# Two-layer hybrid block: linear attention, then recurrent mixing, with routed experts

A Trainium2 kernel in raw Bass, and a series of changes to it. Each change is traced through the code, then its result is given.

The kernel runs two layers over 32 tiles of 128 tokens, in eight groups of four tiles. In each layer it mixes the tokens, routes every token to one of the experts, and Pool sends the rows to a sorted DRAM array by indirect DMA. The expert phase then walks ST = 39 slots: SP loads `xs`, DVE normalises, PE transposes and multiplies, ACT and DVE apply the ReLU, DVE adds the result and Pool scatters it. Routing of the last two batches ends inside the first slots of that phase. Each engine has its own instruction stream, and semaphore counts, kept per layer as `AS` and `BS` or continued across layers, order all shared buffers and PSUM banks.

## The inputs

The reference program's inputs, by name, type and shape:

~~~text
L0_attn_a_x: float32 [4, 1024, 128]
L0_attn_a_W_q: float32 [128, 64]
L0_attn_a_W_k: float32 [128, 64]
L0_attn_a_W_v: float32 [128, 64]
L0_attn_a_W_o: float32 [64, 128]
L0_attn_b_time_decay: float32 [128]
L0_attn_b_time_mix_k: float32 [128]
L0_attn_b_time_mix_v: float32 [128]
L0_attn_b_time_mix_r: float32 [128]
L0_attn_b_Wk: float32 [128, 128]
L0_attn_b_Wv: float32 [128, 128]
L0_attn_b_Wr: float32 [128, 128]
L0_attn_b_Wo: float32 [128, 128]
L0_ffn_router_W: float32 [128, 8]
L0_ffn_router_b: float32 [8]
L0_ffn_W1: float32 [8, 128, 512]
L0_ffn_b1: float32 [8, 512]
L0_ffn_W2: float32 [8, 512, 128]
L0_ffn_b2: float32 [8, 128]
~~~

## The kernel

This version passes the check below. Parts that the changes do not touch are left out, as marked.

~~~python
from contextlib import ExitStack
import concourse.bass as bass
from concourse import mybir
ALU = mybir.AluOpType
ACT = mybir.ActivationFunctionType
F32 = mybir.dt.float32
BF16 = mybir.dt.bfloat16
I32 = mybir.dt.int32
AX_X = mybir.AxisListType.X
P = 128
GT = 4
EPS = 1e-5
ROUND = 16582912.0
NB = 3
ND = 16
NW = 4
RW = 132
RSTD = P
MEAN = P + 1
GATE = P + 2
IDC = P + 3
NOWHERE = 65536
NORM_BATCHES = [[0], [1], [2, 3], [4, 5], [6, 7]]
MIX_NORM_BATCHES = [[0], [1], [2], [3], [4], [5], [6, 7]]
ROUTE_BATCHES = [[g] for g in range(8)]
STAGES = [(3, 9), (6, 12), (7, 18)]
CHOOSE_AT, COUNT_AT, PLACE_AT, TABLE_AT = 3, 5, 5, 7
TABLE_STEPS = (3, 1, 2)
ALL, WIDE = 9, 13
def after(eng, sem, n):
    if n > 0:
        eng.wait_ge(sem, n)
def batch_of(batches, g):
    return next(b for b, groups in enumerate(batches) if g in groups)
def batch_ending(batches, g):
    return next((b for b, groups in enumerate(batches) if groups[-1] == g), None)
def hybrid_block(nc, x, w_q, w_k, w_v, w_o, time_decay, mix_v, mix_r, rw_v, rw_r, rw_o,
                 router_w, router_b, w1b, w2, b2, out):
    B, T, D = x.shape
    H = w_q.shape[1]
    E, _, W1C = w1b.shape
    DF = w2.shape[1]
    assert D == P and 2 * H == P
    TOK = B * T
    NT = TOK // P
    NG = NT // GT
    assert T // P // GT == 2
    assert NORM_BATCHES[-1][-1] == ROUTE_BATCHES[-1][-1] == NG - 1
    C = DF // P
    ST = NT + E - 1
    GW = GT * P
    YC = P + 1 + E
    VC = H + E
    KC = VC + H
    LASTB = len(ROUTE_BATCHES) - 1
    LASTG = NG - 1
# ... lines 57 to 60 left out
    CAP = TOK + P
    CAPT = CAP // P
    SPARE = E - 1
    SR = E * CAP + SPARE * P
    x_tok = x.rearrange("b t d -> (b t) d")
    out_tok = out.rearrange("b t d -> (b t) d")
    sorted_rows = [nc.dram_tensor(f"sorted{l}", [SR, RW], F32).ap() for l in range(2)]
    sorted_tiles = [a.rearrange("(n p) w -> n p w", p=P) for a in sorted_rows]
    x_mid = nc.dram_tensor("x_mid", [TOK, D], F32).ap()
    x_src = [x_tok, x_mid]
    x_new = [x_mid, out_tok]
    with ExitStack() as ctx:
        def sb(name, shape, dt=F32):
            return ctx.enter_context(nc.sbuf_tensor(name, shape, dt))
        def sem(name):
            return ctx.enter_context(nc.semaphore(name))
        def psum(name, shape):
            return ctx.enter_context(nc.psum_tensor(name, shape, F32))
# ... lines 79 to 151 left out
        le = sb("le", [P, NT, E])
        sm = sb("sm", [P, NT])
        rv = sb("rv", [P, NT, E])
        top = sb("top", [P, NT])
        oh = sb("oh", [P, NT, E], BF16)
        posb = [sb(f"posb{b}", [P, GT * len(groups) + 1, E]) for b, groups in enumerate(ROUTE_BATCHES)]
        pick = sb("pick", [P, NT, E])
        place = sb("place", [P, NT], I32)
        ntile = sb("ntile", [1, len(STAGES), 2, E])
        gone = sb("gone", [1, len(STAGES), E + 1])
        behind = sb("behind", [1, len(STAGES), E])
        cumt = sb("cumt", [1, len(STAGES), E])
        jump = sb("jump", [1, len(STAGES), E])
        cover = sb("cover", [1, len(STAGES), E + 1])
        taken = sb("taken", [1, len(STAGES), E])
        past = sb("past", [1, ST, E])
        prod = sb("prod", [1, ST, E])
        skip = sb("skip", [1, ST])
        ends = sb("ends", [1, E], I32)
        etab = sb("etab", [1, ST], I32)
        rtab = sb("rtab", [1, ST], I32)
        pad = sb("pad", [P, RW])
        pad16 = sb("pad16", [16, P // 16, RW])
        xs = [sb(f"xs{b}", [P, RW]) for b in range(ND)]
        xsn = [sb(f"xsn{b}", [P, D]) for b in range(NB)]
        xsT = [sb(f"xsT{b}", [P, P]) for b in range(NB)]
        w1all = sb("w1all", [P, E, W1C])
        w1s = [sb(f"w1s{b}", [P, W1C]) for b in range(NW)]
        hT = [sb(f"hT{b}", [P, C, P]) for b in range(NB)]
        ys = [sb(f"ys{b}", [P, D]) for b in range(ND)]
        s_const = sem("s_const")
        s_memset = sem("s_memset")
        s_zeroed = sem("s_zeroed")
        s_wattn = sem("s_wattn")
        s_wo = sem("s_wo")
# ... lines 187 to 194 left out
        BOTH = "st1 rs1 xn xT xTe st2 ve2 rs2 lead oh pos posb place xnew lgs".split()
        AS = {n: sem(f"a_{n}") for n in BOTH + ("qkp vp rel v phi z zq kvT kv scores am upd state o oe y "
                                                "dmax rden lold lnew").split()}
        BS = {n: sem(f"b_{n}") for n in BOTH + "xnd scan mix sig vm x2T x2Te logits lnew".split()}
        s_le = [sem(f"s_le{l}") for l in range(2)]
        s_gate = [sem(f"s_gate{l}") for l in range(2)]
        s_route = [sem(f"s_route{l}") for l in range(2)]
        s_table = [sem(f"s_table{l}") for l in range(2)]
        s_etab = [sem(f"s_etab{l}") for l in range(2)]
        s_ends = [sem(f"s_ends{l}") for l in range(2)]
        s_gone = [sem(f"s_gone{l}") for l in range(2)]
        s_pad = sem("s_pad")
        s_spare = sem("s_spare")
        s_fill = [sem(f"s_fill{l}") for l in range(2)]
        s_sent = [[sem(f"s_sent{l}{s}") for s in range(len(STAGES))] for l in range(2)]
        s_xs = [sem(f"s_xs{b}") for b in range(ND)]
        s_w1all = sem("s_w1all")
        s_w1 = sem("s_w1")
        s_sct = [sem(f"s_sct{b}") for b in range(ND)]
        s_xsn = sem("s_xsn")
        s_xsT = sem("s_xsT")
        s_xsTe = sem("s_xsTe")
        s_hA = sem("s_hA")
        s_hD = sem("s_hD")
        s_rA = sem("s_rA")
        s_rD = sem("s_rD")
        s_pre = sem("s_pre")
        s_ye = sem("s_ye")
        s_ys = sem("s_ys")
        def stage_of_batch(b):
            return next(s for s, (last, _) in enumerate(STAGES) if b <= last)
        def stage_slots(s):
            first = sum(n for _, n in STAGES[:s])
            return range(first, first + STAGES[s][1])
        def stage_of_slot(i):
            return next(s for s in range(len(STAGES)) if i in stage_slots(s))
        def rows_of_stage(s):
            return GT * sum(len(groups) for b, groups in enumerate(ROUTE_BATCHES) if stage_of_batch(b) == s)
        def tiles(g):
            return slice(g * GT, (g + 1) * GT)
        def span(groups):
            return slice(groups[0] * GT, (groups[-1] + 1) * GT)
        def val(t):
            return rows[:, t, 0:D]
        def column(c, t):
            return rows[:, t, c:c + 1].rearrange("p t o -> p (t o)")
        def per_tile(a, n):
            return a.unsqueeze(2).to_broadcast([P, n, E])
        def dmas(l, i, nbuf):
            return 16 * (l * len(range(i % nbuf, ST, nbuf)) + i // nbuf + 1)
        def ring_total(l, b, nbuf):
            return 16 * l * len(range(b, ST, nbuf))
        def in_16(a):
            return a.rearrange("(p r) w -> p r w", p=16)
        def on_act(i):
            return C if i < ALL else C // 2 + 1 if i < WIDE else C // 2
        def shared(l, i):
            return l * (ST - ALL) + max(0, i + 1 - ALL)
        def entry(eng, name, table, i, last):
            r = eng.alloc_register(name)
            eng.reg_load(r, table[0:1, i:i + 1])
            return eng.snap(r, donate=True, min_val=0, max_val=last)
        def opens_stage(i):
            return i == stage_slots(stage_of_slot(i))[0]
        def x2_bank(g):
            return bank[1] if g == LASTG else bank[3]
        def fill_rows(eng, l, e):
            r = entry(eng, f"end_{l}_{e}", ends, e, E * CAP - P)
            eng.dma_start(in_16(sorted_rows[l][bass.ds(r, P), :]), pad16[:]).then_inc(s_fill[l], 16)
        block = ctx.enter_context(nc.Block())
        @block.sync
        def _(sp):
            def load_x(l, g):
                src = x_src[l].rearrange("(n p) d -> p n d", p=P)
                sp.dma_start(rows[:, tiles(g), 0:D], src[:, tiles(g), :]).then_inc(s_x_in[g], 16)
# ... lines 270 to 274 left out
            for l in range(2):
# ... lines 276 to 302 left out
                for s in range(len(STAGES)):
# ... lines 304 to 309 left out
                    sp.wait_ge(s_etab[l], 2 * (s + 1))
                    sp.wait_ge(s_sent[l][s], 16 * (rows_of_stage(s) + (l == 0 and s == 0)))
                    for i in stage_slots(s):
                        load_xs(l, i)
# ... lines 314 to 316 left out
        def _(pool):
            nc.gpsimd.memset(neg_half[:], -0.5)
            nc.gpsimd.memset(ident[:], 0.0)
            nc.gpsimd.memset(center[:], -1.0 / P)
            nc.gpsimd.memset(ones_col[:], 1.0).then_inc(s_memset, 1)
            pool.wait_ge(s_memset, 1)
            nc.gpsimd.affine_select(out=ident[:], in_=ident[:], compare_op=ALU.not_equal, fill=1.0, base=0,
                                    pattern=[[-1, P]], channel_multiplier=1)
            nc.gpsimd.affine_select(out=center[:], in_=center[:], compare_op=ALU.not_equal, fill=1.0 - 1.0 / P,
                                    base=0, pattern=[[-1, P]], channel_multiplier=1).then_inc(s_const, 1)
            def late_constants():
                nc.gpsimd.memset(causal[:], 1.0)
                nc.gpsimd.memset(before[:], 1.0)
                nc.gpsimd.memset(ones_bf[:], 1.0)
                nc.gpsimd.memset(pad[:, 0:IDC], 0.0)
                nc.gpsimd.memset(pad[:, IDC:IDC + 1].bitcast(I32), NOWHERE)
                nc.gpsimd.memset(pad16[:, :, 0:IDC], 0.0)
                nc.gpsimd.memset(pad16[:, :, IDC:IDC + 1].bitcast(I32), NOWHERE).then_inc(s_pad, 1)
                pool.wait_ge(s_pad, 1)
                nc.gpsimd.affine_select(out=causal[:], in_=causal[:], compare_op=ALU.is_ge, fill=0.0, base=0,
                                        pattern=[[1, P]], channel_multiplier=-1)
                nc.gpsimd.affine_select(out=before[:], in_=before[:], compare_op=ALU.is_gt, fill=0.0, base=0,
                                        pattern=[[1, P]], channel_multiplier=-1)
                nc.gpsimd.iota(rev8[:], pattern=[[-1, E]], base=E, channel_multiplier=0,
                               allow_small_or_imprecise_dtypes=True)
                nc.gpsimd.iota(cap8[:], pattern=[[CAP, E]], base=0, channel_multiplier=0,
                               allow_small_or_imprecise_dtypes=True)
                nc.gpsimd.iota(capt8[:], pattern=[[CAPT, E]], base=0, channel_multiplier=0,
                               allow_small_or_imprecise_dtypes=True)
                for s, (_, slots) in enumerate(STAGES):
                    first = stage_slots(s)[0]
                    nc.gpsimd.iota(slot_i[:, first:first + slots], pattern=[[1, slots]], base=0,
                                   channel_multiplier=0, allow_small_or_imprecise_dtypes=True)
                nc.gpsimd.iota(column(IDC, slice(0, NT)).bitcast(I32), pattern=[[P, NT]], base=0,
                               channel_multiplier=1).then_inc(s_const, 1)
            def scales(S, b):
                groups = (MIX_NORM_BATCHES if S is BS else NORM_BATCHES)[b]
                t = span(groups)
                n = GT * len(groups)
                pool.wait_ge(S["st1"], 2 * (groups[-1] + 1))
                if S is BS:
                    nc.gpsimd.tensor_scalar(nmean1[:, t], mv1[:, t, 0], -1.0, None, ALU.mult)
                nc.gpsimd.tensor_scalar(veps1[:, t], mv1[:, t, 1], EPS, None, ALU.add).then_inc(S["rs1"], 1)
                pool.wait_ge(S["rs1"], 3 * b + 1)
                nc.gpsimd.tensor_tensor(rstd1[:, t], veps1[:, t], neg_half[:, 0:n], ALU.pow).then_inc(S["rs1"], 1)
                pool.wait_ge(S["rs1"], 3 * b + 2)
                if S is AS:
                    nc.gpsimd.tensor_tensor(std1[:, t], veps1[:, t], rstd1[:, t], ALU.mult).then_inc(S["rs1"], 1)
                else:
                    nc.gpsimd.tensor_tensor(nmr1[:, t], nmean1[:, t], rstd1[:, t], ALU.mult).then_inc(S["rs1"], 1)
            def row_scales(S, b):
                groups = ROUTE_BATCHES[b]
                t = span(groups)
                n = GT * len(groups)
                pool.wait_ge(S["ve2"], b + 1)
                nc.gpsimd.tensor_tensor(column(RSTD, t), veps2[:, t], neg_half[:, 0:n], ALU.pow).then_inc(S["rs2"], 1)
            def z_dot_q(g):
                p = g % 2
                pool.wait_ge(AS["z"], g + 1)
                pool.wait_ge(AS["phi"], g + 1)
                after(pool, AS["y"], g - 1)
                nc.gpsimd.tensor_tensor(op[p][0:H, :], zT[p][:], qk[p][0:H, :], ALU.mult).then_inc(AS["zq"], 1)
            def old_logits(g):
                pool.wait_ge(AS["kv"], g + 1)
                pool.wait_ge(AS["rs1"], 3 * (batch_of(NORM_BATCHES, g) + 1))
                nc.gpsimd.tensor_tensor(lold[:, tiles(g)], kv[g % 2][:, :, H:VC], per_tile(std1[:, tiles(g)], GT),
                                        ALU.mult).then_inc(AS["lold"], 1)
            def rows_ready(l, S, g):
                b = batch_of(ROUTE_BATCHES, g)
                pool.wait_ge(S["xnew"], g + 1)
                pool.wait_ge(S["rs2"], b + 1)
                pool.wait_ge(s_gate[l], 2 * (b + 1))
                pool.wait_ge(S["place"], b + 1)
            def send_tile(l, t):
                b = batch_of(ROUTE_BATCHES, t // GT)
                pool.indirect_dma_start(sorted_rows[l], bass.IndirectOffsetOnAxis(ap=place[:, t:t + 1], axis=0),
                                        rows[:, t, :], None).then_inc(s_sent[l][stage_of_batch(b)], 16)
            def send(l, S, g, half=None):
                if half != 1:
                    rows_ready(l, S, g)
                for t in range(g * GT + (GT // 2 if half == 1 else 0), (g + 1) * GT - (GT // 2 if half == 0 else 0)):
                    send_tile(l, t)
            def scatter(l, i):
                b = i % ND
                pool.wait_ge(s_ys, l * ST + i + 1)
                pool.indirect_dma_start(x_new[l], bass.IndirectOffsetOnAxis(ap=xs[b][:, IDC:IDC + 1].bitcast(I32),
                                                                            axis=0),
                                        ys[b][:], None, bounds_check=last_token, oob_is_err=False
                                        ).then_inc(s_sct[b], 16)
            def experts(l):
                for i in range(ST):
                    scatter(l, i)
                    if i == PLACE_AT:
                        for g in ROUTE_BATCHES[LASTB]:
                            send(l, (AS, BS)[l], g)
            def first_indirect():
                pool.indirect_dma_start(x_new[0], bass.IndirectOffsetOnAxis(ap=pad[:, IDC:IDC + 1].bitcast(I32), axis=0),
                                        pad[:, 0:P], None, bounds_check=last_token, oob_is_err=False
                                        ).then_inc(s_sent[0][0], 16)
            r_last = pool.alloc_register("last_token")
            pool.reg_mov(r_last, TOK - 1)
            last_token = pool.snap(r_last, min_val=0, max_val=TOK - 1)
            scales(AS, 0)
            scales(AS, 1)
            late_constants()
            for b in range(2, len(NORM_BATCHES) - 1):
                scales(AS, b)
            first_indirect()
            for k in range(NG + 1):
                if k == 2:
                    scales(AS, len(NORM_BATCHES) - 1)
                after(pool, AS["oh"], k - 2)
                if 0 <= k - 1 < NG:
                    z_dot_q(k - 1)
                if k == NG:
                    send(0, AS, k - 4, 1)
                if k - 2 >= 0:
                    old_logits(k - 2)
                    row_scales(AS, k - 2)
                if 4 <= k < NG:
                    send(0, AS, k - 4, 1)
                if k - 3 >= 0:
                    send(0, AS, k - 3, 0)
            send(0, AS, LASTG - 2, 1)
            old_logits(LASTG)
            send(0, AS, LASTG - 1, 0)
            row_scales(AS, LASTB)
            send(0, AS, LASTG - 1, 1)
            experts(0)
            for b in range(5):
                scales(BS, b)
            for k in range(NG + 1):
                if 0 <= k - 1 < LASTB:
                    row_scales(BS, k - 1)
                if k == 1:
                    scales(BS, 5)
                if k == 3:
                    scales(BS, 6)
                if k == NG:
                    send(1, BS, k - 2, 0)
                    row_scales(BS, LASTB)
                    send(1, BS, k - 2, 1)
                elif k - 2 >= 0:
                    send(1, BS, k - 2)
            experts(1)
        @block.scalar
        def _(act):
            act.dma_start(wraw[:, 0:H], w_q).then_inc(s_wattn, 16)
            act.dma_start(wraw[:, H:2 * H], w_k).then_inc(s_wattn, 16)
            act.dma_start(wraw[:, 2 * H:3 * H], w_v).then_inc(s_wattn, 16)
            act.dma_start(wraw[:, 3 * H:3 * H + E], router_w).then_inc(s_wattn, 16)
            def fetch_table(function):
                act.wait_ge(s_memset, 1)
                nc.scalar.activation(unread[:], neg_half[:], function)
            def norm(S, g):
                p = g % 2
                b = batch_of(MIX_NORM_BATCHES if S is BS else NORM_BATCHES, g)
                act.wait_ge(S["rs1"], 3 * b + (2 if S is AS else 3))
                after(act, S["xT"], g - 1)
                for j in range(GT // 2 if S is BS and g == 0 else GT):
                    t = g * GT + j
                    if S is AS:
                        last = nc.scalar.activation(xn[p][:, j], val(t), ACT.Copy, scale=rstd1[:, t:t + 1])
                    else:
                        last = nc.scalar.activation(xn[p][:, j], val(t), ACT.Identity, bias=nmr1[:, t:t + 1],
                                                    scale=rstd1[:, t:t + 1])
                last.then_inc(S["xn"], 1)
            def evac_xT(S, g, read):
                act.wait_ge(S["xT"], g + 1)
                after(act, S[read], g - 1)
                nc.scalar.copy(xnT[g % 2][:], bank[0][:]).then_inc(S["xTe"], 1)
            def lexp(l, S, b):
                t = span(ROUTE_BATCHES[b])
                act.wait_ge(S["lead"], b + 1)
                nc.scalar.activation(le[:, t], ld[:, t], ACT.Exp).then_inc(s_le[l], 1)
            def row_veps(S, b):
                t = span(ROUTE_BATCHES[b])
                act.wait_ge(S["st2"], 2 * (ROUTE_BATCHES[b][-1] + 1))
                nc.scalar.activation(veps2[:, t], column(GATE, t), ACT.Copy, bias=EPS).then_inc(S["ve2"], 1)
            def phi_parts(g):
# ... lines 497 to 500 left out
            def evac_v(g):
                act.wait_ge(AS["vp"], g + 1)
                after(act, AS["kvT"], g - 1)
                nc.scalar.copy(vT[g % 2][:], bank[2][0:VC, :]).then_inc(AS["v"], 1)
# ... lines 505 to 511 left out
            def evac_o(g):
                act.wait_ge(AS["o"], g + 1)
                after(act, AS["y"], g - 1)
                nc.scalar.copy(op[g % 2][H:P, :], bank[5][H:P, :]).then_inc(AS["oe"], 1)
            def turned_weights():
                act.wait_ge(s_wc_pe, 2)
                nc.scalar.copy(woT[:], bank[3][:, 0:H]).then_inc(s_wc_act, 1)
            def router_weights():
                act.wait_ge(s_wc_pe, 3)
                nc.scalar.copy(wox[H:P, D + 1:YC], bank[3][H:P, H:H + E]).then_inc(s_wc_act, 1)
# ... lines 522 to 567 left out
            def mix_slot(k):
# ... lines 569 to 577 left out
                if k == 0:
                    gates_of_mix(0)
                if k == LASTG:
                    copy_w1(1, 0)
                    copy_w1(1, 1)
# ... lines 583 to 585 left out
                if k - 1 >= 0:
                    row_veps(BS, k - 1)
                if k - 2 >= 0:
                    lexp(1, BS, k - 2)
                if k - 1 >= 0:
                    evac_x2T(k - 1)
            def experts(l):
                def evac_xs(i):
                    act.wait_ge(s_xsT, l * ST + i + 1)
                    nc.scalar.copy(xsT[i % NB][:], bank[0][:, 0:P]).then_inc(s_xsTe, 1)
                def relu(i):
                    act.wait_ge(s_hA, l * ST + i + 1)
                    for c in range(on_act(i)):
                        last = nc.scalar.activation(hT[i % NB][:, c], bank[2 + i % 2][:, c * P:(c + 1) * P], ACT.Relu,
                                                    bias=w1s[i % NW][:, DF + c:DF + c + 1])
                    last.then_inc(s_rA, 1)
                evac_xs(0)
                if l == 0:
                    copy_w1(0, 1)
                evac_xs(1)
                relu(0)
                if l == 1:
                    evac_x2T(LASTG)
                copy_w1(l, 2)
                for i in range(ST):
                    if i + 2 < ST:
                        evac_xs(i + 2)
                    if i + 1 < ST:
                        relu(i + 1)
                    if i == 0:
                        lexp(l, (AS, BS)[l], LASTB - 1)
                    if i == l:
                        row_veps((AS, BS)[l], LASTB)
                    if i == CHOOSE_AT + 1:
                        lexp(l, (AS, BS)[l], LASTB)
                    if i + 3 < ST:
                        copy_w1(l, i + 3)
            fetch_table(ACT.Exp)
            norm(AS, 0)
            act.wait_ge(s_wc_pe, 1)
            nc.scalar.copy(wc[:], bank[1][:, 0:3 * H + E]).then_inc(s_wc_act, 1)
            evac_xT(AS, 0, "vp")
            norm(AS, 1)
            for k in range(NG + 1):
# ... lines 630 to 643 left out
        def _(dve):
            def moments(S, w, g):
                done = S[("st1", "st2")[w - 1]]
                stats = (stats1, stats2)[w - 1]
                for t in range(g * GT, (g + 1) * GT):
                    last = nc.vector.bn_stats(stats[:, t], val(t))
                last.then_inc(done, 1)
                dve.wait_ge(done, 2 * g + 1)
                for t in range(g * GT, (g + 1) * GT):
                    to = mv1[:, t] if w == 1 else rows[:, t, MEAN:MEAN + 2]
                    last = nc.vector.bn_aggr(to, stats[:, t])
                last.then_inc(done, 1)
            def first_moments(l, g):
                dve.wait_ge(s_x_in[g], 16 * (l + 1))
                moments((AS, BS)[l], 1, g)
            def choose(l, S, b, half=None):
                t = span(ROUTE_BATCHES[b])
                n = GT * len(ROUTE_BATCHES[b])
# ... lines 662 to 672 left out
            def logits_of(l, S, b, t, n, step):
                dve.wait_ge(S["rs2"], b + 1)
                if l == 0:
                    dve.wait_ge(AS["lold"], ROUTE_BATCHES[b][-1] + 1)
                    step(nc.vector.tensor_tensor(lsum[:, t], lnew[:, t], lold[:, t], ALU.add))
                    sums = lsum[:, t]
# ... lines 679 to 681 left out
                else:
                    dve.wait_ge(S["logits"], ROUTE_BATCHES[b][-1] + 1)
                    sums = bank[6][:, 0:n * E].rearrange("p (j e) -> p j e", e=E)
                nc.vector.tensor_tensor(ls[:, t], sums, per_tile(column(RSTD, t), n), ALU.mult
# ... lines 686 to 690 left out
            def argmax_of(S, b, t, n, rev, step):
# ... lines 692 to 697 left out
                nc.vector.tensor_tensor(oh[:, t], rev, per_tile(top[:, t], n), ALU.is_equal).then_inc(S["oh"], 1)
            def placed(l, S, b):
                t = span(ROUTE_BATCHES[b])
                n = GT * len(ROUTE_BATCHES[b])
                counts = bank[1] if b >= LASTB - 1 else (attn_counts, bank[7])[l]
                dve.wait_ge(S["pos"], b + 1)
                so_far = cap8[:] if b == 0 else posb[b - 1][:, GT * len(ROUTE_BATCHES[b - 1])]
                nc.vector.tensor_tensor(posb[b][:], counts[:, 0:(n + 1) * E].rearrange("p (j e) -> p j e", e=E),
                                        so_far.unsqueeze(1).to_broadcast([P, n + 1, E]), ALU.add
                                        ).then_inc(S["posb"], 1)
                dve.wait_ge(S["posb"], 2 * b + 1)
                nc.vector.tensor_tensor(pick[:, t], posb[b][:, 0:n], oh[:, t], ALU.mult).then_inc(S["posb"], 1)
                dve.wait_ge(s_le[l], b + 1)
                nc.vector.tensor_reduce(sm[:, t], le[:, t], AX_X, ALU.add).then_inc(s_gate[l], 1)
                dve.wait_ge(S["posb"], 2 * b + 2)
                with nc.allow_low_precision(reason="whole numbers below 2**24"):
                    nc.vector.tensor_reduce(place[:, t], pick[:, t], AX_X, ALU.add).then_inc(S["place"], 1)
                dve.wait_ge(s_gate[l], 2 * b + 1)
                nc.vector.reciprocal(column(GATE, t), sm[:, t]).then_inc(s_gate[l], 1)
                if b == LASTB:
                    nc.vector.tensor_copy(ends[:], posb[b][0:1, n]).then_inc(s_ends[l], 1)
            outs = pair6[:, :, 0:2 * YC].rearrange("p b (j c) -> p b j c", c=YC)
            def by_bank(a):
                return a.rearrange("p (b j) -> p b j", b=2)
# ... lines 722 to 728 left out
            def add_attention(g):
# ... lines 730 to 734 left out
                for j in range(GT):
                    v = val(g * GT + j)
                    last = nc.vector.scalar_tensor_tensor(out=v, in0=outs[:, j // 2, j % 2, 0:D],
                                                          scalar=rden[:, g * GT + j:g * GT + j + 1], in1=v,
                                                          op0=ALU.mult, op1=ALU.add)
                last.then_inc(AS["xnew"], 1)
            def mask_scores(g):
                dve.wait_ge(AS["scores"], g + 1)
# ... lines 743 to 768 left out
            def attn_slot(k):
# ... lines 770 to 777 left out
                if 0 <= k - 2:
                    dve.wait_ge(AS["xnew"], k - 1)
                    moments(AS, 2, k - 2)
                if 0 <= k - 1 < LASTG:
# ... lines 782 to 814 left out
            def add_mix(g):
# ... lines 816 to 823 left out
                v = rows[:, tiles(g), 0:D]
                nc.vector.tensor_tensor(v, v, tm[:], ALU.add).then_inc(BS["xnew"], 1)
            def mix_slot(k):
                if 0 <= k - 1:
# ... lines 828 to 832 left out
                if 0 <= k - 1:
                    dve.wait_ge(BS["xnew"], k)
                    moments(BS, 2, k - 1)
                if k + 1 < NG:
# ... lines 837 to 846 left out
                if k == LASTG - 1:
                    slot_table(1, 0, (0, 1, 2))
            def keep_logits():
                dve.wait_ge(BS["logits"], NG)
                nc.vector.tensor_copy(lnew[:, tiles(LASTG)], bank[5][:, 0:GT * E].rearrange("p (j e) -> p j e", e=E)
                                      ).then_inc(BS["lnew"], 1)
# ... lines 853 to 856 left out
            def slot_table(l, s, parts):
# ... lines 858 to 866 left out
                def per_slot(a):
                    return a.unsqueeze(1).to_broadcast([1, count, E])
# ... lines 869 to 879 left out
                if 1 in parts:
# ... lines 881 to 886 left out
                    with nc.allow_low_precision(reason="whole numbers below 2**24"):
                        nc.vector.tensor_reduce(etab[:, i], past[:, i, 0:E - 1], AX_X, ALU.add).then_inc(s_etab[l], 1)
                if 2 in parts:
                    step(nc.vector.tensor_tensor(prod[:, i], past[:, i], per_slot(jump[:, s]), ALU.mult))
# ... lines 891 to 893 left out
                if 3 in parts:
# ... lines 895 to 898 left out
                    else:
                        step(nc.vector.tensor_tensor(taken[:, s], cover[:, s, 1:E + 1], cover[:, s, 0:E], ALU.subtract))
                        step(nc.vector.tensor_tensor(gone[:, s + 1, 0:E], taken[:, s], gone[:, s, 0:E], ALU.add))
                    nc.vector.tensor_scalar(behind[:, s + 1], gone[:, s + 1, 1:E + 1], float(CAPT), None, ALU.add
                                            ).then_inc(s_gone[l], 1)
                    dve.wait_ge(s_gone[l], s + 1)
# ... lines 905 to 910 left out
                    return
                dve.wait_ge(s_setup_dve, 2)
                for w in range(2):
                    src = (bank[6][:, 0:P], bank[7][:, P:2 * P])[w]
                    share = (0.5, 1.0)[w]
                    nc.vector.tensor_scalar(wx[:, w], src, vec[:, 1 + w:2 + w], share, ALU.mult, ALU.mult)
                    last = nc.vector.tensor_scalar(wp[:, w], src, mix_c[:, w:w + 1], share, ALU.mult, ALU.mult)
                last.then_inc(s_setup_dve, 1)
            def experts(l):
                def norm_rows(i):
                    b = i % ND
                    dve.wait_ge(s_xs[b], dmas(l, i, ND))
                    if i == NB:
                        dve.wait_ge(s_xsT, l * ST + 1)
                    nc.vector.tensor_scalar(xsn[i % NB][:], xs[b][:, 0:D], xs[b][:, MEAN:MEAN + 1],
                                            xs[b][:, RSTD:RSTD + 1], ALU.subtract, ALU.mult).then_inc(s_xsn, 1)
                def hidden(i):
                    b = i % ND
                    e = entry(dve, f"b2_{l}_{i}", etab, i, E - 1)
                    if i == 0:
                        dve.wait_ge(s_xsn, l * ST + 1)
                    else:
                        dve.wait_ge(s_pre, l * ST + i)
                    nc.vector.scalar_tensor_tensor(out=xs[b][:, 0:D],
                                                   in0=b2b[:, bass.ds(e, 1), :].rearrange("p o d -> p (o d)"),
                                                   scalar=xs[b][:, GATE:GATE + 1], in1=xs[b][:, 0:D],
                                                   op0=ALU.mult, op1=ALU.add).then_inc(s_pre, 1)
                    if on_act(i) == C:
                        return
                    dve.wait_ge(s_hD, shared(l, i))
                    for c in range(on_act(i), C):
                        f = (c - on_act(i)) * P
                        last = nc.vector.tensor_scalar(hT[i % NB][:, c], bank[4 + i % 2][:, f:f + P],
                                                       w1s[i % NW][:, DF + c:DF + c + 1], 0.0, ALU.add,
                                                       ALU.max)
                    last.then_inc(s_rD, 1)
                def add_y(i):
                    b = i % ND
                    dve.wait_ge(s_ye, l * ST + i + 1)
                    if i == ST - 1:
                        dve.wait_ge(s_pre, l * ST + i + 1)
                    nc.vector.scalar_tensor_tensor(out=ys[b][:], in0=bank[6 + i % 2][:, 0:P],
                                                   scalar=xs[b][:, GATE:GATE + 1], in1=xs[b][:, 0:D],
                                                   op0=ALU.mult, op1=ALU.add).then_inc(s_ys, 1)
                S = (AS, BS)[l]
                final = len(STAGES) - 1
                dve.wait_ge(s_w2, 16 * (1 + E))
                if l == 0:
                    denominators(LASTG)
                    add_attention(LASTG)
                    norm_rows(0)
                else:
                    norm_rows(0)
                    add_mix(LASTG)
                norm_rows(1)
                hidden(0)
                norm_rows(2)
                choose(l, S, LASTB - 1)
                for i in range(ST):
                    if i + 3 < ST:
                        norm_rows(i + 3)
                    if i + 1 < ST:
                        hidden(i + 1)
                    if i == 0 and l == 0:
                        dve.wait_ge(S["xnew"], NG)
                        moments(S, 2, LASTG)
                        placed(l, S, LASTB - 1)
                    add_y(i)
                    if i == 0 and l == 1:
                        keep_logits()
                        placed(l, S, LASTB - 1)
                        dve.wait_ge(S["xnew"], NG)
                        moments(S, 2, LASTG)
                    if i == 1:
                        slot_table(l, 0, (3,))
                        slot_table(l, 1, (0,))
                    if i == 2:
                        slot_table(l, 1, (1, 2))
                    if i == TABLE_AT - 1:
                        slot_table(l, 1, (3,))
                    if i == CHOOSE_AT:
                        choose(l, S, LASTB, 0)
                    if i == CHOOSE_AT + 1:
                        choose(l, S, LASTB, 1)
                    if i == PLACE_AT:
                        placed(l, S, LASTB)
                    if TABLE_AT <= i < TABLE_AT + 3:
                        slot_table(l, final, (i - TABLE_AT,))
# ... lines 999 to 1023 left out
        def _(pe):
            def weights():
                pe.wait_ge(s_const, 1)
                pe.wait_ge(s_wattn, 16 * 4)
                nc.tensor.matmul(bank[1][:, 0:3 * H + E], center[:], wraw[:], start=True, stop=True
                                 ).then_inc(s_wc_pe, 1)
            def turn_output_weights():
                pe.wait_ge(s_wo, 16 * 3)
                nc.tensor.transpose(bank[3][:, 0:H], wo_lo[:], ident[0:H, 0:H]).then_inc(s_wc_pe, 1)
# ... lines 1033 to 1036 left out
            def transpose_x(S, g):
# ... lines 1038 to 1043 left out
                last.then_inc(S["xT"], 1)
            def count(S, b, to):
                t = span(ROUTE_BATCHES[b])
                n = GT * len(ROUTE_BATCHES[b])
                pe.wait_ge(S["oh"], b + 1)
                after(pe, S["posb"], 2 * b - 1)
                nc.tensor.matmul(to[:, 0:n * E], before[:], oh[:, t].rearrange("p j e -> p (j e)"), start=True,
                                 stop=False, skip_group_check=True)
                for j in range(n):
                    o = oh[:, t.start + j:t.start + j + 1].to_broadcast([P, n - j, E])
                    last = nc.tensor.matmul(to[:, E * (j + 1):E * (n + 1)].rearrange("p (i e) -> p i e", e=E),
                                            ones_bf[:], o, start=False, stop=(j == n - 1), skip_group_check=True)
                last.then_inc(S["pos"], 1)
# ... lines 1057 to 1133 left out
            def warm_up(n):
                pe.wait_ge(s_const, 1)
                for _ in range(n):
                    nc.tensor.matmul(bank[4][:, 0:P], ident[:], ident[:], start=True, stop=True)
            def keep_clock(n):
                for _ in range(n):
                    nc.tensor.matmul(bank[0][:], ident[:], w2s[:, 0].rearrange("f c d -> f (c d)"), start=True, stop=True)
            def attn_slot(k):
# ... lines 1142 to 1159 left out
                if 3 <= k < NG:
                    pe.wait_ge(AS["xnew"], k - 1)
                    count(AS, k - 3, attn_counts)
                if 0 <= k - 1:
# ... lines 1164 to 1166 left out
                if k == NG:
                    pe.wait_ge(AS["xnew"], k - 1)
                    count(AS, k - 3, attn_counts)
                if k < NG:
                    project_v(k)
            def mix_to(g, j):
                return mix_pair[g % 2][:, j // 2, 2 * P * (j % 2):2 * P * (j % 2 + 1)]
# ... lines 1174 to 1188 left out
            def transpose_x2(g):
                pe.wait_ge(BS["xnew"], g + 1)
                after(pe, BS["x2Te"], g)
                for j in range(GT):
                    last = nc.tensor.transpose(x2_bank(g)[:, j * P:(j + 1) * P], val(g * GT + j), ident[:])
                last.then_inc(BS["x2T"], 1)
            def logits(g):
                pe.wait_ge(BS["x2Te"], g + 1)
                to = bank[5] if g == LASTG else bank[6]
                if g < LASTG:
                    after(pe, BS["lgs"], g)
                for j in range(GT):
                    last = nc.tensor.matmul(to[:, E * j:E * (j + 1)],
                                            x2T[g % 2][:, j * P:(j + 1) * P], wc[:, 3 * H:3 * H + E],
                                            start=True, stop=True)
                last.then_inc(BS["logits"], 1)
            def mix_slot(k):
                if k == 0:
# ... lines 1207 to 1227 left out
            def setup_product():
                pe.wait_ge(s_setup_dve, 1)
                nc.tensor.matmul(bank[6][:, 0:P], rwv[:], rwoT[:], start=True, stop=True).then_inc(s_setup_pe, 1)
            def experts(l):
                S = (AS, BS)[l]
                def turn(i):
                    pe.wait_ge(s_xsn, l * ST + i + 1)
                    nc.tensor.transpose(bank[0][:, 0:P], xsn[i % NB][:], ident[:]).then_inc(s_xsT, 1)
                def first(i):
                    pe.wait_ge(s_xsTe, l * ST + i + 1)
# ... lines 1238 to 1246 left out
                def second(i):
                    if opens_stage(i):
                        pe.wait_ge(s_etab[l], 2 * stage_of_slot(i) + 1)
                    after(pe, s_ys, l * ST + i - 1)
                    e = entry(pe, f"w2_{l}_{i}", etab, i, E - 1)
                    pe.wait_ge(s_rA, l * ST + i + 1)
                    for c in range(C):
                        if c == on_act(i):
                            pe.wait_ge(s_rD, shared(l, i))
                        mm = nc.tensor.matmul(bank[6 + i % 2][:, 0:P], hT[i % NB][:, c],
                                              w2s[:, bass.ds(e, 1), c, :].rearrange("p o d -> p (o d)"),
                                              start=(c == 0), stop=(c == C - 1))
                    mm.then_inc(s_ye, 1)
                if l == 0:
                    project_out(LASTG)
# ... lines 1262 to 1266 left out
                else:
                    pe.wait_ge(BS["vm"], LASTG)
                    first(0)
                turn(1)
                if l == 1:
                    transpose_x2(LASTG)
                for i in range(ST):
                    if i + 1 < ST:
                        if l == 1 and i + 1 == 3:
                            pe.wait_ge(BS["lnew"], 1)
                        first(i + 1)
                    if i + 2 < ST:
                        turn(i + 2)
                    if i == COUNT_AT:
                        count(S, LASTB, bank[1])
                    if i == 0:
                        if l == 0:
                            pe.wait_ge(AS["xnew"], NG)
                            pe.wait_ge(AS["lnew"], NG)
                        else:
                            pe.wait_ge(BS["lgs"], LASTB)
                    if i == 0 and l == 0:
                        count(S, LASTB - 1, bank[1])
                    second(i)
                    if i == 0 and l == 1:
                        logits(LASTG)
                        count(S, LASTB - 1, bank[1])
            warm_up(12)
            weights()
            warm_up(5)
            transpose_x(AS, 0)
            warm_up(3)
            for k in range(NG + 1):
                attn_slot(k)
                if k == 0:
                    router_weights()
                    pe.wait_ge(s_const, 2)
                    pe.wait_ge(s_zeroed, 2)
# ... lines 1305 to 1314 left out
_INS = ['L0_attn_a_x', 'L0_attn_a_W_q', 'L0_attn_a_W_k', 'L0_attn_a_W_v', 'L0_attn_a_W_o',
# ... lines 1316 to 1318 left out
def kernel(**inputs):
# ... lines 1320 to 1328 left out
    for name in _INS:
        a = _np.ascontiguousarray(inputs[name])
        arrays[f"in_{name}"] = a
        args.append(nc.dram_tensor(f"in_{name}", a.shape, _mybir.dt.from_np(a.dtype), kind="ExternalInput").ap())
    out = nc.dram_tensor("out", inputs['L0_attn_a_x'].shape, _mybir.dt.float32, kind="ExternalOutput").ap()
# ... lines 1334 to 1337 left out
~~~

## The check

Each version is built for the chip and then run in the instruction-level simulator with its race detector on. The run must end, and the outputs must be finite and agree with the reference within bounds. A version can fail by a data race (a PSUM bank conflict among them), a semaphore race, a deadlock, NaN or inf, wrong values, a read of memory that it has not written, or a refusal by the build. The simulator fills memory that was never written with NaN and refuses most reads of bytes that still belong to an earlier tile.

## Change 1, to the kernel above

~~~diff
--- before.py
+++ after.py
@@ -401,9 +401,10 @@
                 pool.wait_ge(s_ys, l * ST + i + 1)
                 pool.indirect_dma_start(x_new[l], bass.IndirectOffsetOnAxis(ap=xs[b][:, IDC:IDC + 1].bitcast(I32),
                                                                             axis=0),
-                                        ys[b][:], None, bounds_check=last_token, oob_is_err=False
+                                        ys[b][:], None, bounds_check=TOK - 1, oob_is_err=False
                                         ).then_inc(s_sct[b], 16)
             def experts(l):
+                row_scales((AS, BS)[l], LASTB)
                 for i in range(ST):
                     scatter(l, i)
                     if i == PLACE_AT:
@@ -411,11 +412,8 @@
                             send(l, (AS, BS)[l], g)
             def first_indirect():
                 pool.indirect_dma_start(x_new[0], bass.IndirectOffsetOnAxis(ap=pad[:, IDC:IDC + 1].bitcast(I32), axis=0),
-                                        pad[:, 0:P], None, bounds_check=last_token, oob_is_err=False
+                                        pad[:, 0:P], None, bounds_check=TOK - 1, oob_is_err=False
                                         ).then_inc(s_sent[0][0], 16)
-            r_last = pool.alloc_register("last_token")
-            pool.reg_mov(r_last, TOK - 1)
-            last_token = pool.snap(r_last, min_val=0, max_val=TOK - 1)
             scales(AS, 0)
             scales(AS, 1)
             late_constants()
@@ -439,9 +437,7 @@
                     send(0, AS, k - 3, 0)
             send(0, AS, LASTG - 2, 1)
             old_logits(LASTG)
-            send(0, AS, LASTG - 1, 0)
-            row_scales(AS, LASTB)
-            send(0, AS, LASTG - 1, 1)
+            send(0, AS, LASTG - 1)
             experts(0)
             for b in range(5):
                 scales(BS, b)
@@ -452,11 +448,7 @@
                     scales(BS, 5)
                 if k == 3:
                     scales(BS, 6)
-                if k == NG:
-                    send(1, BS, k - 2, 0)
-                    row_scales(BS, LASTB)
-                    send(1, BS, k - 2, 1)
-                elif k - 2 >= 0:
+                if k - 2 >= 0:
                     send(1, BS, k - 2)
             experts(1)
         @block.scalar
@@ -614,7 +606,7 @@
                         relu(i + 1)
                     if i == 0:
                         lexp(l, (AS, BS)[l], LASTB - 1)
-                    if i == l:
+                    if i == 1:
                         row_veps((AS, BS)[l], LASTB)
                     if i == CHOOSE_AT + 1:
                         lexp(l, (AS, BS)[l], LASTB)
@@ -971,13 +963,10 @@
                         norm_rows(i + 3)
                     if i + 1 < ST:
                         hidden(i + 1)
-                    if i == 0 and l == 0:
-                        dve.wait_ge(S["xnew"], NG)
-                        moments(S, 2, LASTG)
-                        placed(l, S, LASTB - 1)
                     add_y(i)
-                    if i == 0 and l == 1:
-                        keep_logits()
+                    if i == 0:
+                        if l == 1:
+                            keep_logits()
                         placed(l, S, LASTB - 1)
                         dve.wait_ge(S["xnew"], NG)
                         moments(S, 2, LASTG)
@@ -1285,11 +1274,10 @@
                             pe.wait_ge(AS["lnew"], NG)
                         else:
                             pe.wait_ge(BS["lgs"], LASTB)
-                    if i == 0 and l == 0:
-                        count(S, LASTB - 1, bank[1])
                     second(i)
-                    if i == 0 and l == 1:
-                        logits(LASTG)
+                    if i == 0:
+                        if l == 1:
+                            logits(LASTG)
                         count(S, LASTB - 1, bank[1])
             warm_up(12)
             weights()
~~~

The change moves Pool's `row_scales` for `LASTB` into `experts`, uses a constant `bounds_check`, and puts `row_veps`, `moments`, `placed` and `count` in the same slot order in both layers. Two things are to be checked: whether Pool's waits on `place` and `ve2` before its first `scatter` close no cycle, and whether `count` after `second(0)` finds `bank[1]` free.

Pool's `send(0, AS, LASTG - 1)` waits `place` >= 7, and `row_scales` then waits `ve2` >= 8, both ahead of `scatter(0)`. The seventh `place` follows `add_y(0)`, which needs `second(0)`; that waits for `s_ys` at -1 in layer 0 (no wait) and 38 in layer 1, where it is old. The eighth `ve2` needs `st2` 16 from `moments` in DVE's slot 0 and ACT's `evac_xs(3)` and `relu(2)`. These use slots 0 to 3, whose rows belong to stage 0, batches 0 to 3, sent before either wait. None of them needs a scatter of the same layer, since `xs` has 16 buffers. `rs2` reaches 8 in `experts`, one write per column, and `logits_of` for that batch first asks at slot 3. No cycle closes.

In layer 0 `count` moves behind `second(0)`, which writes `bank[6]`; the `xnew` and `lnew` waits still precede it on PE. In layer 1 `transpose_x2(LASTG)` fills `bank[1]`, and `logits(LASTG)` waits `x2Te` >= 8 before `count`. The next `count` there waits `posb` >= 13, raised by the add that reads the bank. `bank[1]` is free each time.

Verdict: it passes the check.

Result: the version passed the check.

## Change 2, on top of change 1

~~~diff
--- before.py
+++ after.py
@@ -401,7 +401,7 @@
                 pool.wait_ge(s_ys, l * ST + i + 1)
                 pool.indirect_dma_start(x_new[l], bass.IndirectOffsetOnAxis(ap=xs[b][:, IDC:IDC + 1].bitcast(I32),
                                                                             axis=0),
-                                        ys[b][:], None, bounds_check=TOK - 1, oob_is_err=False
+                                        ys[b][:], None, bounds_check=last_token, oob_is_err=False
                                         ).then_inc(s_sct[b], 16)
             def experts(l):
                 row_scales((AS, BS)[l], LASTB)
@@ -412,8 +412,11 @@
                             send(l, (AS, BS)[l], g)
             def first_indirect():
                 pool.indirect_dma_start(x_new[0], bass.IndirectOffsetOnAxis(ap=pad[:, IDC:IDC + 1].bitcast(I32), axis=0),
-                                        pad[:, 0:P], None, bounds_check=TOK - 1, oob_is_err=False
+                                        pad[:, 0:P], None, bounds_check=last_token, oob_is_err=False
                                         ).then_inc(s_sent[0][0], 16)
+            r_last = pool.alloc_register("last_token")
+            pool.reg_mov(r_last, TOK - 1)
+            last_token = pool.snap(r_last, min_val=0, max_val=TOK - 1)
             scales(AS, 0)
             scales(AS, 1)
             late_constants()
@@ -606,7 +609,7 @@
                         relu(i + 1)
                     if i == 0:
                         lexp(l, (AS, BS)[l], LASTB - 1)
-                    if i == 1:
+                    if i == l:
                         row_veps((AS, BS)[l], LASTB)
                     if i == CHOOSE_AT + 1:
                         lexp(l, (AS, BS)[l], LASTB)
@@ -963,10 +966,13 @@
                         norm_rows(i + 3)
                     if i + 1 < ST:
                         hidden(i + 1)
+                    if i == 0 and l == 0:
+                        dve.wait_ge(S["xnew"], NG)
+                        moments(S, 2, LASTG)
+                        placed(l, S, LASTB - 1)
                     add_y(i)
-                    if i == 0:
-                        if l == 1:
-                            keep_logits()
+                    if i == 0 and l == 1:
+                        keep_logits()
                         placed(l, S, LASTB - 1)
                         dve.wait_ge(S["xnew"], NG)
                         moments(S, 2, LASTG)
~~~

The change restores the `last_token` register, runs layer 0's last `row_veps` at `i == 0`, and puts layer 0's `moments` and `placed` ahead of `add_y(0)`. Two things are to be checked: whether `second(0)` and the `count` after it can finish without `add_y(0)`, so that `placed` gets its `pos`, and whether `st2` reaches `row_veps`'s count without waiting on later ACT work.

In layer 0 `placed(l, S, LASTB - 1)` waits `pos` >= 7, raised by the `count` that PE runs after `second(0)`. `second(0)` calls `after(pe, s_ys, l * ST + i - 1)` with -1, which emits no wait. Its `s_rA` >= 1 comes from `relu(0)`, ahead of ACT's loop. `count` waits `oh` >= 7, from the `choose` ahead of DVE's loop, and `posb` >= 11, from batch 5. `placed` also waits `s_le` >= 7, from `lexp` at `i == 0`; the `evac_xs(2)` and `relu(1)` before it use `turn(2)` and `first(1)`, which PE issues before `second(0)`. So `pos` 7 and `s_ye` 1 are posted without `add_y(0)`.

`row_veps` waits `st2` >= 16, and `moments(S, 2, LASTG)` posts 15 and 16. It waits for `xnew` >= 8, from `add_attention(LASTG)` before the loop, and for its own 15. Ahead of it, `norm_rows(3)` needs `s_xs[3]` and the first `turn`, and `hidden(1)` needs `s_pre` >= 1. `moments` also precedes `placed`. None of this waits on ACT work behind `row_veps`, so `ve2` reaches 8 and Pool's `row_scales` proceeds. `last_token` is set before its first use.

Verdict: it passes the check.

Result: the version passed the check.

## Change 3, to the kernel above

~~~diff
--- before.py
+++ after.py
@@ -1,3 +1,4 @@
+import itertools
 from contextlib import ExitStack
 import concourse.bass as bass
 from concourse import mybir
@@ -26,6 +27,7 @@
 STAGES = [(3, 9), (6, 12), (7, 18)]
 CHOOSE_AT, COUNT_AT, PLACE_AT, TABLE_AT = 3, 5, 5, 7
 TABLE_STEPS = (3, 1, 2)
+PAUSE = 320
 ALL, WIDE = 9, 13
 def after(eng, sem, n):
     if n > 0:
@@ -171,6 +173,7 @@
         etab = sb("etab", [1, ST], I32)
         rtab = sb("rtab", [1, ST], I32)
         pad = sb("pad", [P, RW])
+        idle_row = sb("idle_row", [1, PAUSE])
         pad16 = sb("pad16", [16, P // 16, RW])
         xs = [sb(f"xs{b}", [P, RW]) for b in range(ND)]
         xsn = [sb(f"xsn{b}", [P, D]) for b in range(NB)]
@@ -204,6 +207,7 @@
         s_ends = [sem(f"s_ends{l}") for l in range(2)]
         s_gone = [sem(f"s_gone{l}") for l in range(2)]
         s_pad = sem("s_pad")
+        s_pause = sem("s_pause")
         s_spare = sem("s_spare")
         s_fill = [sem(f"s_fill{l}") for l in range(2)]
         s_sent = [[sem(f"s_sent{l}{s}") for s in range(len(STAGES))] for l in range(2)]
@@ -403,12 +407,19 @@
                                                                             axis=0),
                                         ys[b][:], None, bounds_check=last_token, oob_is_err=False
                                         ).then_inc(s_sct[b], 16)
+            def pause(n):
+                after(pool, s_pause, n)
+                nc.gpsimd.memset(idle_row[:], 0.0).then_inc(s_pause, 1)
             def experts(l):
+                pauses = itertools.count(l * (ST + GT))
                 for i in range(ST):
+                    pause(next(pauses))
                     scatter(l, i)
                     if i == PLACE_AT:
-                        for g in ROUTE_BATCHES[LASTB]:
-                            send(l, (AS, BS)[l], g)
+                        rows_ready(l, (AS, BS)[l], LASTG)
+                        for t in range(LASTG * GT, NT):
+                            pause(next(pauses))
+                            send_tile(l, t)
             def first_indirect():
                 pool.indirect_dma_start(x_new[0], bass.IndirectOffsetOnAxis(ap=pad[:, IDC:IDC + 1].bitcast(I32), axis=0),
                                         pad[:, 0:P], None, bounds_check=last_token, oob_is_err=False
@@ -452,11 +463,7 @@
                     scales(BS, 5)
                 if k == 3:
                     scales(BS, 6)
-                if k == NG:
-                    send(1, BS, k - 2, 0)
-                    row_scales(BS, LASTB)
-                    send(1, BS, k - 2, 1)
-                elif k - 2 >= 0:
+                if k - 2 >= 0:
                     send(1, BS, k - 2)
             experts(1)
         @block.scalar
~~~

The change puts a `memset` of `idle_row`, chained through `s_pause`, before each `scatter` and each late `send_tile` in Pool's `experts`, and replaces layer 1's split send around `row_scales` with one `send`. Two things are to be checked: whether the counts passed to `pause` match `s_pause` across both layers, and whether `BS["rs2"]` reaches the count that `logits_of` and `rows_ready` await for `LASTB`.

`experts` starts its counter at `l * (ST + GT)`, 0 and then 43. One layer calls `pause` 39 times for the scatters and 4 times for tiles 28 to 31, so layer 0 takes n = 0 to 42 and leaves `s_pause` at 43. Layer 1 begins with 43. Each `memset` of `idle_row` waits for the one before it, and this place holds.

Each `row_scales` adds one to `rs2`. In layer 1 the loop calls `row_scales(BS, k - 1)` while `k - 1 < LASTB`, for batches 0 to 6. The removed branch held the only call for batch 7, so `BS["rs2"]` ends at 7.

At slot 3 of layer 1 DVE enters `choose(l, S, LASTB, 0)`, and `logits_of` waits `S["rs2"]` >= 8. DVE stops after `add_y(3)`, with `s_ys` at 39 + 4 = 43 and `s_xsn` at 39 + 7 = 46. Pool's `scatter(4)` needs `s_ys` 44, PE's `turn(7)` needs `s_xsn` 47, and ACT's `lexp` for `LASTB` needs `lead` 8, all from DVE (the increment of `lead` is in a line left out). Pool's later `rows_ready` would itself ask for `rs2` 8, and nothing behind it raises that count. Every engine stays parked.

Verdict: it deadlocks.

Result: the version deadlocked.

~~~text
DeadlockException: Deadlock detected!
simulate(): machine quiescent with 8 timeline(s) still parked — deadlock:
  Core 0: DVE is stuck at I-4772 (EventSemaphore, just before kernel.py:692): b_rs2 (Sem162) is 7 and must be >= 8. Everything found on this core that adds to it has run; PL I-1359 (TensorTensor, kernel.py:376) is the last in program order.
  Core 0: SP is stuck at I-585 (TensorLoad, kernel.py:259): s_sct4 (Sem226) is 48 and must be >= 64. PL I-1411 (DMACopy, kernel.py:406) would add 16, but PL is stuck at it; 2 more instructions would add to it.
  Core 0: PL is stuck at I-1411 (DMACopy, kernel.py:406): s_ys (Sem247) is 43 and must be >= 44. DVE I-4791 (TensorScalarPtr, kernel.py:959) would add 1, but comes 9 instructions after I-4772, where DVE is stuck; 34 more instructions would add to it.
[cut]
~~~
